# A change to a kernel

A Trainium2 kernel in raw Bass. Each change is traced through the code before it is run; then its result is given, and at the end why.

## The inputs

From the reference program:

~~~python
kernel_name = 'mk_decoder_postln_d1_seqx_r4_f02ba1'
~~~

The reference program's inputs, by name, type and shape:

~~~text
x: float32 [16, 256, 256]
ctx_1024: float32 [16, 256, 256]
itok_BxSx2_0_63: int32 [16, 256, 2]
L0_attn_qkv_weight: float32 [768, 256]
L0_attn_proj_weight: float32 [256, 256]
L0_attn_proj_bias: float32 [256]
L0_xattn_Wq: float32 [256, 256]
L0_xattn_Wk: float32 [256, 256]
L0_xattn_Wv: float32 [256, 256]
L0_xattn_Wo: float32 [256, 256]
L0_xattn_bo: float32 [256]
L0_ffn_U1: float32 [256, 64]
L0_ffn_V1: float32 [64, 1024]
L0_ffn_b1: float32 [1024]
L0_ffn_U2: float32 [1024, 64]
L0_ffn_V2: float32 [64, 256]
L0_ffn_b2: float32 [256]
~~~

## The kernel

This version passes the check below. Parts that the changes do not touch are left out, as marked.

~~~python
from contextlib import ExitStack
import numpy as np
import concourse.bass as bass
from concourse import mybir
F32 = mybir.dt.float32
F32R = mybir.dt.float32r
F16 = mybir.dt.float16
I32 = mybir.dt.int32
U32 = mybir.dt.uint32
ALU = mybir.AluOpType
ACT = mybir.ActivationFunctionType
AX = mybir.AxisListType
P = 128
B, T, C = 16, 256, 256
TT = T // P
CC = C // P
H1, D1 = 32, 8
G1 = P // D1
H2, D2 = 16, 16
PR = 2 * D2
TR = P // 2
SR = PR + D2
NB = 3
HEADS = [8 * c + 2 * e + 4 * s + f for c in range(CC) for e in range(2) for s in range(2) for f in range(2)]
NQ = 8
HC = 4
HP = 32
VW = P + G1
R, F = 64, 1024
FB = 512
NFB = B * T // FB
NF = F // P
SCALE = float(D2) ** -0.5
LN_EPS = 1e-5
DEN_EPS = 1e-15
MAX_UNIT = 256.0
MAX_CLAMP = 1.6e7
MAGIC = 1.5 * 2.0 ** 23
TWO_PI = 2 * np.pi
PI_A = 6.28125
PI_B = float(np.float32(np.float32((TWO_PI - PI_A) * 2 ** 20).round() / 2 ** 20))
PI_C = float(np.float32(TWO_PI - PI_A - PI_B))
HALF_PI = float(np.float32(np.pi / 2))
PI_LOW = 3.1415925
def wait(eng, sem, value):
    if not isinstance(value, int) or value > 0:
        eng.wait_ge(sem, value)
def build(nc, a):
    ctx = ExitStack()
    with ctx:
        def sb(name, shape, dt=F32):
            return ctx.enter_context(nc.sbuf_tensor(name, shape, dt))
        def pb(name, shape, dt=F32):
            return ctx.enter_context(nc.psum_tensor(name, shape, dt))
        def sem(name):
            return ctx.enter_context(nc.semaphore(name))
        def parts(name, shape):
            return sb(name + "_h", shape, F32R), sb(name + "_l", shape, F32R)
# ... lines 59 to 66 left out
        w_d2 = parts("w_d2", [P, C])
        w_u1 = sb("w_u1", [P, CC, 2 * R])
        w_u2 = sb("w_u2", [P, NF, R])
# ... lines 70 to 77 left out
        minus_half = sb("minus_half", [P, TT])
# ... lines 79 to 93 left out
        xs_fm = parts("xs_fm", [P, CC, T])
# ... lines 95 to 100 left out
        lin_tm = sb("lin_tm", [P, TT, C])
# ... lines 102 to 129 left out
        att_raw = sb("att_raw", [P, CC, T])
        y2 = sb("y2", [P, TT, C])
        stage_d2 = y2[:, 0]
        st2 = sb("st2", [P, TT, 6])
        mv2 = sb("mv2", [P, TT, 2])
        ve2 = sb("ve2", [P, TT])
        rs2 = sb("rs2", [P, TT])
        x2_tm = sb("x2_tm", [P, TT, C])
        x2_fm = sb("x2_fm", [P, CC, T])
        p_hi = sb("p_hi", [P, T], F32R)
        gel = early.rearrange("p (g t) -> p g t", t=FB)
        qf_fm = [t[:].rearrange("p c t -> p (c t)") for t in xs_fm]
        x2_blk = x_tm
        y3 = x_fm
        st3 = sb("st3", [P, 2, TT, 6])
        mv3 = sb("mv3", [P, 2, TT, 2])
        ve3 = sb("ve3", [P, 2, TT])
        nm3 = sb("nm3", [P, 2, TT])
        rs3 = sb("rs3", [P, 2, TT])
        y_out = c_fm
        SC = [pb(f"SC{i}", [P, HC, T]) for i in range(2)]
        FR = [pb(f"FR{i}", [P, 512]) for i in range(2)]
        BK = [pb(f"BK{i}", [P, 512]) for i in range(2)]
        s_stage = [sem(f"s_stage{i}") for i in range(10)]
        s_early_const = sem("s_early_const")
        s_w_rest = sem("s_w_rest")
        s_b_p1, s_b_o2, s_b_ff2 = sem("s_b_p1"), sem("s_b_o2"), sem("s_b_ff2")
        s_pos = sem("s_pos")
# ... lines 158 to 167 left out
        s_x2_in = [sem(f"s_x2_in{i}") for i in range(2)]
        s_out = [sem(f"s_out{i}") for i in range(2)]
# ... lines 170 to 176 left out
        s_x1_hi, s_p_hi, s_qf_hi = sem("s_x1_hi"), sem("s_p_hi"), sem("s_qf_hi")
# ... lines 178 to 183 left out
        s_wo_mm, s_x2t_mm, s_p_mm = map(sem, ("s_wo_mm", "s_x2t_mm", "s_p_mm"))
        s_h_mm, s_u2_mm, s_ff_mm = map(sem, ("s_h_mm", "s_u2_mm", "s_ff_mm"))
        s_q1_ev, s_kv1_ev, s_k2_ev, s_v2_ev, s_vk_ev, s_lin_ev = map(
            sem, ("s_q1_ev", "s_kv1_ev", "s_k2_ev", "s_v2_ev", "s_vk_ev", "s_lin_ev"))
        s_lint_ev, s_proj_ev, s_x1t_ev, s_q2_ev = map(sem, ("s_lint_ev", "s_proj_ev", "s_x1t_ev", "s_q2_ev"))
        s_max, s_shift_ev, s_exp = map(sem, ("s_max", "s_shift_ev", "s_exp"))
        s_pvc_ev, s_pvd_ev = sem("s_pvc_ev"), sem("s_pvd_ev")
        s_att_ev, s_attt_ev, s_wo_ev, s_x2t_ev, s_p_ev = map(
            sem, ("s_att_ev", "s_attt_ev", "s_wo_ev", "s_x2t_ev", "s_p_ev"))
        s_gelu, s_qf_ev, s_y3 = map(sem, ("s_gelu", "s_qf_ev", "s_y3"))
        s_q_part, s_k_part = sem("s_q_part"), sem("s_k_part")
        s_q_rot, s_k_rot = sem("s_q_rot"), sem("s_k_rot")
        s_k_rope, s_q_rope = sem("s_k_rope"), sem("s_q_rope")
        s_lin_den = sem("s_lin_den")
        s_shift_part, s_shift = sem("s_shift_part"), sem("s_shift")
        s_rden2 = sem("s_rden2")
        s_st1, s_mv1, s_ve1 = sem("s_st1"), sem("s_mv1"), sem("s_ve1")
        s_st2, s_mv2, s_ve2 = sem("s_st2"), sem("s_mv2"), sem("s_ve2")
        s_st3, s_mv3, s_ve3 = sem("s_st3"), sem("s_mv3"), sem("s_ve3")
        s_rs1, s_rs2, s_rs3 = sem("s_rs1"), sem("s_rs2"), sem("s_rs3")
        s_mr1 = sem("s_mr1")
        s_xb, s_x1, s_x1b, s_x2, s_x2b, s_y = map(sem, ("s_xb", "s_x1", "s_x1b", "s_x2", "s_x2b", "s_y"))
        s_apart = sem("s_apart")
        def wait_apart(eng, sem, value):
            wait(eng, sem, value)
            eng.sem_inc(s_apart, 1)
        N_W_REST = 5
        N_K_DMA, N_Q_DMA = 4, 2
        def on(i):
            return 0 <= i < B
        LAST = B - 1
        S1_GROUPS = (0, 2, 1, 3)
        def flat(ap):
            return ap.rearrange("p a b -> p (a b)")
# ... lines 218 to 223 left out
        N_STAGED = [16, 16, 16, 16, 16, 16, 16, 16, 32, 32]
        KV1, KV1_C1, Q1, K2, V2, P1, Q2, O2, V1, DD2 = range(10)
        N_DVE_LO = 6
        SA, SB = SC
# ... lines 228 to 231 left out
        def _(sp):
            def load_x_fm(m):
                wait(sp, s_xs, m - 1)
                sp.dma_start(x_fm[:, m % 2], a["x_fm"][m]).then_inc(s_x_fm[m % 2], 16)
            def load_x_tm(m):
                wait(sp, s_proj_ev, m - 1)
                sp.dma_start(x_tm[:, m % 2], a["x_tm"][m]).then_inc(s_x_tm[m % 2], 16)
            def load_c(m):
                wait(sp, s_cs, m - 1)
                sp.dma_start(c_fm[:, m % 2], a["c_fm"][m]).then_inc(s_c_fm[m % 2], 16)
            def place_k(n):
                sp.wait_ge(s_k_rope, n + 1)
                wait(sp, s_s2_mm, NQ * (n - 2))
                for e in range(2):
                    for s in range(2):
# ... lines 247 to 251 left out
            def place_q(n):
                sp.wait_ge(s_q_rope, n + 1)
                grp = q_grp[n % NB][:].rearrange("p (c e) t -> p e c t", e=2)
                for s in range(2):
                    src, dst = TR * s + PR, TR * s
                    sp.dma_start(grp[dst:dst + PR, 1], grp[src:src + PR, 0]).then_inc(s_q_placed[n % NB], 16)
            def stage_in(k, dst, name):
                sp.dma_start(dst, a[name]).then_inc(s_stage[k], 16)
# ... lines 260 to 290 left out
            def tables_in(lo, hi, done):
                for i, dst in enumerate((cos_t, sin_t)):
                    sp.dma_start(dst[:, lo:hi], a["rope"][i].rearrange("c h f n -> (c h f) n")[:, lo:hi].unsqueeze(0)
                                 .broadcast_to([8, D2, hi - lo])).then_inc(done, 16)
            def tables_of_pair(k):
                tables_in((2 * k + 2) * T, (2 * k + 4) * T, s_tab_in[k % 2])
            tables_in(0, 2 * T, s_tab_first)
            def keep(q):
                sp.wait_ge(s_x2b, q + 1)
                sp.dma_start(a["x2"][q], x2b[:, q % 2]).then_inc(s_x2_out[q % 2], 16)
# ... lines 301 to 335 left out
            def fetch(i, h):
                sp.dma_start(x2_blk[:, h], a["x2"][bass.ds(2 * i + h, 1)].rearrange("o p t c -> (o p) t c")
                             ).then_inc(s_x2_in[h], 16)
            def ffn_block(i, more=True):
                for h in range(2):
                    if more:
                        sp.wait_ge(s_y3, 2 * i + h + 1)
                        fetch(i + 1, h)
                for h in range(2):
                    sp.wait_ge(s_y, 4 * i + 2 * h + 2)
                    sp.dma_start(a["out"][bass.ds(2 * i + h, 1)].rearrange("o p t c -> (o p) t c"),
                                 y_out[:, h]).then_inc(s_out[h], 16)
            sp.wait_ge(s_proj_ev, B)
            for h in range(2):
                sp.wait_ge(s_x2_out[h], 16)
                fetch(0, h)
            keep(LAST - 1)
            keep(LAST)
            for h in range(2):
# ... lines 355 to 358 left out
            for h in range(2):
                sp.wait_ge(s_out[h], 16 * NFB)
        @block.gpsimd
        def _(pool):
            def split_in(m, src, dst, loaded, used, s_hi, s_lo):
                pool.wait_ge(loaded[m % 2], 16 * (m // 2 + 1))
                for done, count in used:
                    wait(pool, done, count)
                hi, lo, x = flat(dst[0][:]), flat(dst[1][:]), flat(src[:, m % 2])
                pool.tensor_scalar(hi, x, 1.0, 0.0, ALU.mult, ALU.add).then_inc(s_hi, 1)
                pool.wait_ge(s_hi, m + 1)
                pool.tensor_tensor(lo, x, hi.bitcast(F32), ALU.subtract).then_inc(s_lo, 1)
            def split_x(m):
                split_in(m, x_fm, xs_fm, s_x_fm, ((s_kv1_mm, 2 * m), (s_q1_mm, m)), s_x_hi, s_xs)
            def split_c(m):
                split_in(m, c_fm, cs_fm, s_c_fm, ((s_v2_mm, m), (s_k2_mm, m)), s_c_hi, s_cs)
            def residual_bias(m):
                pool.wait_ge(s_x_tm[m % 2], 16 * (m // 2 + 1))
                if m == 0:
                    pool.wait_ge(s_b_p1, 16)
                pool.tensor_tensor(x_tm[:, m % 2], x_tm[:, m % 2], b_p1[:].unsqueeze(1).broadcast_to([P, TT, C]),
                                   ALU.add).then_inc(s_xb, 1)
            def rope_k(n):
                cos, sin = (t[:, n * T:(n + 1) * T].unsqueeze(1).broadcast_to([P, CC, T]) for t in (cos_t, sin_t))
# ... lines 383 to 386 left out
                pool.wait_ge(s_k2_ev, n + 1)
                pool.tensor_tensor(k_cos[:], k16[:], cos, ALU.mult).then_inc(s_k_part, 1)
                pool.wait_ge(s_k_rot, n + 1)
                pool.tensor_tensor(k_sin[:], k_rot[:], sin, ALU.mult).then_inc(s_k_part, 1)
                if n >= 1:
                    for e in range(2):
                        pool.wait_ge(s_k_placed[(n - 1) % NB][e], 16 * N_K_DMA * ((n - 1) // NB + 1))
                pool.wait_ge(s_k_part, 2 * n + 2)
                pool.tensor_tensor(k_rope[:], k_cos[:], k_sin[:], ALU.add).then_inc(s_k_rope, 1)
            def rope_q(n):
                cos, sin = (t[:, n * T:(n + 1) * T].unsqueeze(1).broadcast_to([P, CC, T]) for t in (cos_t, sin_t))
# ... lines 398 to 405 left out
            def att_scale(p):
                pool.wait_ge(s_rden2, p + 1)
                out = flat(lin_tm[:]).rearrange("p (q b u d) -> p q b u d", q=2, b=T // HP, u=2)
                for half in range(2):
                    part = slice(2 * half, 2 * half + 2)
                    pool.tensor_tensor(out[:, :, :, half], o_tok[:, part, :, 0:D2],
                                       rden2[:, part].unsqueeze(3).broadcast_to([P, 2, T // HP, D2]), ALU.mult
                                       ).then_inc(s_att_ev, 1)
            def att_lo(p):
                pool.wait_ge(s_att_hi, p + 1)
                pool.wait_ge(s_att_raw, p + 1)
                pool.tensor_tensor(flat(att_fm[1][:]), flat(att_raw[:]), flat(att_fm[0][:]).bitcast(F32), ALU.subtract
                                   ).then_inc(s_attt_ev, 1)
            def rstd1(n):
                if n == 0:
                    pool.wait_ge(s_half, 1)
                pool.wait_ge(s_ve1, 2 * n + 2)
                pool.tensor_tensor(rs1[:], ve1[:], minus_half[:], ALU.pow).then_inc(s_rs1, 1)
                pool.wait_ge(s_rs1, n + 1)
                pool.tensor_tensor(mr1[:], nm1[:], rs1[:], ALU.mult).then_inc(s_mr1, 1)
            def residual2(n):
                pool.wait_ge(s_x1, 2 * n + 2)
                if n == 0:
                    pool.wait_ge(s_b_o2, 16)
                wait(pool, s_wo_ev, n - 2)
                pool.tensor_tensor(x1b[:, n % NB], x1_tm[:], b_o2[:].unsqueeze(1).broadcast_to([P, TT, C]),
                                   ALU.add).then_inc(s_x1b, 1)
            def norm2(q):
                pool.wait_ge(s_ve2, 2 * q + 2)
                pool.tensor_tensor(rs2[:], ve2[:], minus_half[:], ALU.pow).then_inc(s_rs2, 1)
                pool.wait_ge(s_rs2, q + 1)
                wait(pool, s_x2t_mm, q)
                for t in range(TT):
                    pool.tensor_scalar(x2_tm[:, t], y2[:, t], nm2[:, t:t + 1], rs2[:, t:t + 1],
                                       ALU.add, ALU.mult).then_inc(s_x2, 1)
            def keep_x2(q):
                pool.wait_ge(s_x2, 2 * q + 2)
                if q == 0:
                    pool.wait_ge(s_b_ff2, 16)
                wait(pool, s_x2_out[q % 2], 16 * (q // 2))
                pool.tensor_tensor(x2b[:, q % 2], x2_tm[:],
                                   b_ff2[:].unsqueeze(1).broadcast_to([P, TT, C]), ALU.add).then_inc(s_x2b, 1)
# ... lines 448 to 480 left out
            def weights_lo(k, done):
                pool.wait_ge(s_w_hi, k + 1)
                src, hi, lo = split[k]
                pool.tensor_tensor(lo, src, hi.bitcast(F32), ALU.subtract).then_inc(done, 1)
            split_x(1)
            residual_bias(0)
# ... lines 487 to 514 left out
            def norm3(i):
                for h in range(2):
                    pool.wait_ge(s_ve3, 4 * i + 2 * h + 2)
                    pool.tensor_tensor(rs3[:, h], ve3[:, h], minus_half[:], ALU.pow).then_inc(s_rs3, 1)
                    wait_apart(pool, s_rs3, 2 * i + h + 1)
                    if not isinstance(i, int) or i > 0:
                        wait_apart(pool, s_out[h], 16 * i)
                    for t in range(TT):
                        pool.tensor_scalar(y_out[:, h, t], y3[:, h, t], nm3[:, h, t:t + 1], rs3[:, h, t:t + 1],
                                           ALU.add, ALU.mult).then_inc(s_y, 1)
            norm3(0)
            with pool.Fori(1, NFB) as i:
                norm3(i)
        @block.scalar
        def _(act):
            act.dma_start(freq[:], a["freq"]).then_inc(s_pos, 16)
            act.dma_start(c_fm[:, 0], a["c_fm"][0]).then_inc(s_c_fm[0], 16)
            for k, name in ((K2, "w_k2"), (V2, "w_v2")):
                act.dma_start(split[k][0], a[name]).then_inc(s_stage[k], 16)
            act.dma_start(ident16[:], a["ident16"]).then_inc(s_w_rest, 16)
            act.dma_start(b_p1[:], a["b_p1"].unsqueeze(0).broadcast_to([P, C])).then_inc(s_b_p1, 16)
            def weights_hi(k):
                act.wait_ge(s_stage[k], N_STAGED[k])
                src, hi, _ = split[k]
                act.activation(hi, src, ACT.Copy).then_inc(s_w_hi, 1)
            for k in (KV1, KV1_C1, Q1, K2, V2):
                weights_hi(k)
            act.wait_ge(s_ang, 8)
            act.activation(tab[:, 0], red[:, 1], ACT.Sin).then_inc(s_tab, 1)
            act.activation(tab[:, 1], red[:, 0], ACT.Sin).then_inc(s_tab, 1)
            act.activation(tab[:, 2], red[:, 0], ACT.Sin, scale=-1.0).then_inc(s_tab, 1)
            act.wait_ge(s_ones, 1)
            def ev_q1(m):
                act.wait_ge(s_q1_mm, m + 1)
                act.activation(q1_fm[:].rearrange("p c t -> p (c t)"), BK[0][:], ACT.Relu).then_inc(s_q1_ev, 1)
            def ev_kv1(m, t, src):
                act.wait_ge(s_kv1_mm, 2 * m + t + 1)
                act.activation(kv1_tm[:, t, :, 0:P], src[:].rearrange("p (c e) -> p c e", e=P),
                               ACT.Relu).then_inc(s_kv1_ev, 1)
            def ev_v2(n, src=BK[0]):
                if n == 0:
                    act.wait_ge(s_v_ones, NB)
                act.wait_ge(s_v2_mm, n + 1)
                act.activation(v_aug[n % NB][:, :, :, 0:D2],
                               src[:].rearrange("p (t h d) -> p t h d", t=TT, h=H2),
                               ACT.Copy).then_inc(s_v2_ev, 1)
            def ev_k2(n, src=FR[0]):
                act.wait_ge(s_k2_mm, n + 1)
                wait(act, s_k_rope, n)
                act.activation(flat(k16[:]), src[:], ACT.Copy).then_inc(s_k2_ev, 1)
            def ev_q2(n, src=FR[0]):
                act.wait_ge(s_q2_mm, n + 1)
                wait(act, s_q_rope, n)
                act.activation(flat(q16[:]), src[:], ACT.Copy).then_inc(s_q2_ev, 1)
            def ev_shift(b):
                act.wait_ge(s_shift_mm, b + 1)
                act.activation(q_grp[b % NB][TR + PR:P], shift_t16[TR + PR:P].unsqueeze(1).broadcast_to([PR, HC, T]),
                               ACT.Copy).then_inc(s_shift_ev, 1)
            def ev_lint(m, src=FR[0]):
                act.wait_ge(s_lint_mm, m + 1)
                act.activation(flat(lin_fm[0][:]), src[:], ACT.Copy).then_inc(s_lin_hi, 1)
            def norm1(n):
                act.wait_ge(s_mr1, n + 1)
                wait(act, s_x1b, n)
                for t in range(TT):
                    act.activation(x1_tm[:, t], y1[:, t], ACT.Identity, bias=mr1[:, t:t + 1],
                                   scale=rs1[:, t:t + 1]).then_inc(s_x1, 1)
            def ev_att(p):
                act.wait_ge(s_att_raw, p + 1)
                wait(act, s_wo_mm, p)
                act.activation(flat(att_fm[0][:]), flat(att_raw[:]), ACT.Copy).then_inc(s_att_hi, 1)
            def ev_x1(n, src=FR[0]):
                act.wait_ge(s_x1t_mm, n + 1)
                act.activation(flat(x1_fm[0][:]), src[:], ACT.Copy).then_inc(s_x1_hi, 1)
            def ev_x2t(q):
                act.wait_ge(s_x2t_mm, q + 1)
                act.activation(x2_fm[:].rearrange("p c t -> p (c t)"), FR[1][:], ACT.Copy).then_inc(s_x2t_ev, 1)
            def ev_p(q):
                act.wait_ge(s_p_mm, q + 1)
                wait(act, s_p_ev, q)
                act.activation(p_hi[R:P], FR[1][R:P, 0:T], ACT.Copy).then_inc(s_p_hi, 1)
                act.activation(p_fm[0:R, q * T:(q + 1) * T], FR[1][0:R, 0:T], ACT.Copy).then_inc(s_p_hi, 1)
# ... lines 597 to 693 left out
            act.preload_act_table(ACT.Gelu_apprx_tanh)
            act.sem_inc(s_gelu, 4)
            def gelu(i, f):
                if not isinstance(i, int) or i > 0:
                    act.wait_ge(s_u2_mm, NF * i - NF + f + 1)
                act.wait_ge(s_h_mm, NF * i + f + 1)
                act.activation(gel[:, f], SC[f % 4 // 2][:].rearrange("p h t -> p (h t)")[
                    :, FB * (f % 2):FB * (f % 2) + FB], ACT.Gelu_apprx_tanh,
                    bias=b_ff1[:, f:f + 1]).then_inc(s_gelu, 1)
            def ev_qf(i):
                act.wait_ge(s_u2_mm, NF * i + NF)
                act.activation(qf_fm[0][:], FR[0][:], ACT.Copy).then_inc(s_qf_hi, 1)
            act.wait_ge(s_pv_mm, NQ * B - 2)
            for f in range(4):
                gelu(0, f)
            act.wait_ge(s_pv_mm, NQ * B)
            gelu(0, 4)
            ev_att(LAST)
            for f in range(5, NF):
                gelu(0, f)
            ev_x2t(LAST - 1)
            ev_p(LAST - 1)
            for f in range(4):
                gelu(1, f)
            ev_qf(0)
            for f in range(4, NF):
                gelu(1, f)
            ev_x2t(LAST)
            ev_p(LAST)
            with act.Fori(2, NFB) as i:
                for f in range(4):
                    gelu(i, f)
                ev_qf(i - 1)
                for f in range(4, NF):
                    gelu(i, f)
            ev_qf(NFB - 1)
        @block.vector
        def _(dve):
            dve.memset(shift16[:].bitcast(F32), 0.0).then_inc(s_zeros, 1)
            for i in range(NB):
                dve.memset(q_grp[i][:].bitcast(F32), 0.0).then_inc(s_q_zeros, 1)
            dve.wait_ge(s_pos, 16 * 3)
            dve.tensor_copy(ang[:], pos[:]).then_inc(s_ang, 1)
            dve.wait_ge(s_ang, 1)
            dve.tensor_scalar(ang[:], ang[:], freq[:, 0:1], None, ALU.mult).then_inc(s_ang, 1)
            dve.wait_ge(s_ang, 2)
            for k, quarter in enumerate((0.0, 0.25)):
                ins = dve.tensor_scalar(turns[:, k], ang[:], 1.0 / TWO_PI, quarter, ALU.mult, ALU.add)
            ins.then_inc(s_ang, 1)
            dve.wait_ge(s_ang, 3)
            dve.tensor_scalar(turns[:], turns[:], MAGIC, -MAGIC, ALU.add, ALU.add).then_inc(s_ang, 1)
            dve.wait_ge(s_ang, 4)
            dve.scalar_tensor_tensor(red[:], turns[:], -PI_A, ang[:].unsqueeze(1).broadcast_to([P, 2, T]),
                                     ALU.mult, ALU.add).then_inc(s_ang, 1)
            dve.wait_ge(s_ang, 5)
            dve.scalar_tensor_tensor(red[:], turns[:], -PI_B, red[:], ALU.mult, ALU.add).then_inc(s_ang, 1)
            def weights_lo(k):
                dve.wait_ge(s_w_hi, k + 1)
                src, hi, lo = split[k]
                dve.tensor_tensor(lo, src, hi.bitcast(F32), ALU.subtract).then_inc(s_w_lo, 1)
            weights_lo(KV1)
            dve.wait_ge(s_ang, 6)
            dve.scalar_tensor_tensor(red[:], turns[:], -PI_C, red[:], ALU.mult, ALU.add).then_inc(s_ang, 1)
            weights_lo(KV1_C1)
            dve.wait_ge(s_ang, 7)
            dve.tensor_scalar(red[:, 0], red[:, 0], PI_LOW, -PI_LOW, ALU.min, ALU.max)
            dve.tensor_scalar(red[:, 1], red[:, 1], HALF_PI, None, ALU.add).then_inc(s_red, 1)
            dve.wait_ge(s_red, 1)
            dve.tensor_scalar(red[:, 1], red[:, 1], PI_LOW, -PI_LOW, ALU.min, ALU.max).then_inc(s_ang, 1)
# ... lines 763 to 766 left out
            def vk(n, src=FR[1]):
                dve.wait_ge(s_vk_mm, n + 1)
                dve.tensor_tensor(vk_sb[:], src[:, 0:CC * VW].rearrange("p (c e) -> p c e", c=CC),
                                  vk_mask[:].unsqueeze(1).broadcast_to([P, CC, VW]), ALU.mult).then_inc(s_vk_ev, 1)
            def lin(n, src=FR):
                den = [src[t][:, 0:CC * VW].rearrange("p (c e) -> p c e", c=CC) for t in range(TT)]
                for t in range(TT):
                    dve.wait_ge(s_lin_mm, 2 * n + t + 1)
                    dve.tensor_scalar(den1[:, t], den[t][:, :, P:VW], DEN_EPS, None, ALU.add).then_inc(s_lin_den, 1)
                dve.wait_ge(s_lin_den, 3 * n + 2)
                dve.reciprocal(rden1[:], den1[:]).then_inc(s_lin_den, 1)
# ... lines 778 to 785 left out
            def turn_halves(dst, src, s_rot):
                dve.stream_shuffle(dst[:].bitcast(U32), src[:].bitcast(U32), [i ^ (D2 // 4) for i in range(32)]
                                   ).then_inc(s_rot, 1)
            def k_halves(n):
                dve.wait_ge(s_k2_ev, n + 1)
                turn_halves(k_rot, k16, s_k_rot)
# ... lines 792 to 799 left out
            def q_halves(n):
                dve.wait_ge(s_q2_ev, n + 1)
                turn_halves(rot, q16, s_q_rot)
# ... lines 803 to 810 left out
            def rope_q_sum(n):
                wait(dve, s_s2_mm, NQ * (n - 2))
                dve.wait_ge(s_q_part, 2 * n + 2)
                dve.tensor_tensor(q_grp[n % NB][:].rearrange("p (c e) t -> p e c t", e=2)[:, 0], q_cos[:], q_sin[:],
                                  ALU.add).then_inc(s_q_rope, 1)
            def lint(n, src=FR[0]):
                dve.wait_ge(s_lin_hi, n + 1)
                dve.tensor_tensor(flat(lin_fm[1][:]), src[:], flat(lin_fm[0][:]).bitcast(F32), ALU.subtract
                                  ).then_inc(s_lint_ev, 1)
            def add1(n, src=FR[1]):
                dve.wait_ge(s_proj_mm, n + 1)
                dve.wait_ge(s_xb, n + 1)
                wait(dve, s_x1, 2 * n)
                dve.tensor_tensor(y1[:], src[:].rearrange("p (t c) -> p t c", t=TT), x_tm[:, n % 2], ALU.add
                                  ).then_inc(s_proj_ev, 1)
            def stats(y, ready, st, s_st, mv, s_mv, base):
                dve.wait_ge(*ready)
                for t in range(TT):
                    dve.bn_stats(st[:, t], y[:, t]).then_inc(s_st, 1)
                for t in range(TT):
                    wait_apart(dve, s_st, base + t + 1)
                    dve.bn_aggr(mv[:, t], st[:, t]).then_inc(s_mv, 1)
                dve.wait_ge(s_mv, base + TT)
            def stats1(n):
                stats(y1, (s_proj_ev, n + 1), st1, s_st1, mv1, s_mv1, 2 * n)
                dve.tensor_scalar(ve1[:], mv1[:, :, 1], LN_EPS, None, ALU.add).then_inc(s_ve1, 1)
                dve.tensor_scalar(nm1[:], mv1[:, :, 0], -1.0, None, ALU.mult).then_inc(s_ve1, 1)
            def ev_x1(n, src=FR[0]):
                dve.wait_ge(s_x1_hi, n + 1)
                dve.tensor_tensor(flat(x1_fm[1][:]), src[:], flat(x1_fm[0][:]).bitcast(F32), ALU.subtract
                                  ).then_inc(s_x1t_ev, 1)
            def ev_p(p):
                dve.wait_ge(s_p_hi, 2 * p + 2)
                dve.tensor_tensor(p_fm[R:P, p * T:(p + 1) * T], FR[1][R:P, 0:T], p_hi[R:P].bitcast(F32),
                                  ALU.subtract).then_inc(s_p_ev, 1)
            def row_max(b, c, src=SA):
                t, q = c % TT, S1_GROUPS[c // TT]
                dve.wait_ge(s_s1_mm, NQ * b + c + 1)
                dve.tensor_reduce(nmax[:, t, :, 2 * q:2 * q + 2], src[:].rearrange("p (s f) t -> p s f t", s=2),
                                  AX.X, ALU.max, negate=True).then_inc(s_max, 1)
# ... lines 851 to 860 left out
            def ev_shift(b):
                dve.wait_ge(s_shift_mm, b + 1)
                dve.tensor_copy(q_grp[b % NB][PR:2 * PR], shift_t16[PR:2 * PR].unsqueeze(1).broadcast_to([PR, HC, T])
                                ).then_inc(s_shift_ev, 1)
            def turn_pv(b, half):
                dve.wait_ge(s_pv_mm, NQ * b + NQ // 2 * (half + 1))
                dve.transpose(o_tok[:, 2 * half:2 * half + 2].rearrange("p q b r -> p (q b r)"), BK[half][:]
                              ).then_inc((s_pvc_ev, s_pvd_ev)[half], 1)
            def att_norm(p):
                dve.wait_ge(s_pvc_ev, p + 1)
                dve.wait_ge(s_pvd_ev, p + 1)
                dve.reciprocal(rden2[:], o_tok[:, :, :, D2]).then_inc(s_rden2, 1)
            def att_turn(p):
                dve.wait_ge(s_att_ev, 2 * p + 2)
                wait(dve, s_attt_ev, p)
                dve.transpose(flat(att_raw[:]), flat(lin_tm[:])).then_inc(s_att_raw, 1)
            def add2(p, src=BK[1]):
                dve.wait_ge(s_wo_mm, p + 1)
                dve.wait_ge(s_x1b, p + 1)
                wait(dve, s_x2, 2 * p)
                dve.tensor_tensor(y2[:], src[:].rearrange("p (t c) -> p t c", t=TT), x1b[:, p % NB], ALU.add
                                  ).then_inc(s_wo_ev, 1)
            def stats2(p):
                stats(y2, (s_wo_ev, p + 1), st2, s_st2, mv2, s_mv2, 2 * p)
                dve.tensor_scalar(ve2[:], mv2[:, :, 1], LN_EPS, None, ALU.add).then_inc(s_ve2, 1)
                dve.tensor_scalar(nm2[:], mv2[:, :, 0], -1.0, None, ALU.mult).then_inc(s_ve2, 1)
# ... lines 887 to 977 left out
            turn_pv(LAST, 0)
            add2(LAST - 1, FR[0])
            turn_pv(LAST, 1)
            att_norm(LAST)
            stats2(LAST - 1)
            att_turn(LAST)
            ev_p(LAST - 1)
            add2(LAST)
            stats2(LAST)
            def ffn_block(i):
                dve.wait_ge(s_qf_hi, i + 1)
                dve.tensor_tensor(qf_fm[1][:], FR[0][:], qf_fm[0][:].bitcast(F32), ALU.subtract
                                  ).then_inc(s_qf_ev, 1)
                for h in range(2):
                    dve.wait_ge(s_ff_mm, 2 * i + h + 1)
                    dve.wait_ge(s_x2_in[h], 16 * (i + 1))
                    if not isinstance(i, int) or i > 0:
                        dve.wait_ge(s_y, 4 * i - 2 + 2 * h)
                    dve.tensor_tensor(y3[:, h], BK[h][:].rearrange("p (t c) -> p t c", t=TT), x2_blk[:, h], ALU.add
                                      ).then_inc(s_y3, 1)
                for h in range(2):
                    stats(y3[:, h], (s_y3, 2 * i + h + 1), st3[:, h], s_st3, mv3[:, h], s_mv3, 4 * i + 2 * h)
                    dve.tensor_scalar(ve3[:, h], mv3[:, h, :, 1], LN_EPS, None, ALU.add).then_inc(s_ve3, 1)
                    dve.tensor_scalar(nm3[:, h], mv3[:, h, :, 0], -1.0, None, ALU.mult).then_inc(s_ve3, 1)
            ffn_block(0)
            ev_p(LAST)
            with dve.Fori(1, NFB) as i:
                ffn_block(i)
        @block.tensor
        def _(pe):
            def product(out, lhs, rhs, chunks=range(CC)):
                for c in chunks:
                    for k, (i, j) in enumerate(((0, 0), (0, 1), (1, 0))):
                        mm = pe.matmul(out, lhs(i, c), rhs(j, c), start=(c + k == 0), stop=(c + k == CC + 1))
                return mm
            def feature_major(out, w, col, x):
                for o in range(CC):
                    mm = product(out[:, o * T:(o + 1) * T],
                                 lambda i, c: w[i][:, c, col + o * P:col + (o + 1) * P], lambda i, c: x[i][:, c])
                return mm
            def q1(m):
                if m >= 3:
                    pe.wait_ge(s_v2_ev, m - 1)
                feature_major(BK[0], w_q1, 0, xs_fm).then_inc(s_q1_mm, 1)
            def kv1(m, t, out):
                if t == 0:
                    pe.wait_ge(s_xs, m + 1)
                    if m >= 3:
                        pe.wait_ge(s_proj_ev, m)
                product(out[:], lambda i, c: xs_fm[i][:, c, t * P:(t + 1) * P],
                        lambda i, c: w_kv1[i][:, c]).then_inc(s_kv1_mm, 1)
# ... lines 1029 to 1037 left out
            def project(dst, src, w, t):
                return product(dst[:, t * C:(t + 1) * C], lambda i, c: src[i][:, c, t * P:(t + 1) * P],
                               lambda i, c: w[i][:, c])
            def k2(n, out=FR[0]):
                pe.wait_ge(s_cs, n + 1)
                if on(n + 1) and n >= 2:
                    pe.wait_ge(s_kv1_ev, 2 * (n + 1) + 2)
                feature_major(out, w_k2, 0, cs_fm).then_inc(s_k2_mm, 1)
            def v2(n, out=BK[0]):
                if n >= 2:
                    pe.wait_ge(s_pvc_ev, n - 1)
                for t in range(TT):
                    mm = project(out, cs_fm, w_v2, t)
                mm.then_inc(s_v2_mm, 1)
            def vk(m, out=FR[1]):
                pe.wait_ge(s_kv1_ev, 2 * m + 2)
                for c in range(CC):
                    for t in range(TT):
                        mm = pe.matmul(out[:, c * VW:(c + 1) * VW], kv1_tm[:, t, c, 0:P], kv1_tm[:, t, CC + c],
                                       start=(t == 0), stop=(t == TT - 1))
                mm.then_inc(s_vk_mm, 1)
# ... lines 1059 to 1070 left out
            def turn(dst, src, done):
                for c in range(CC):
                    for t in range(TT):
                        mm = pe.transpose(dst[:, c * T + t * P:c * T + (t + 1) * P], src[:, t, c * P:(c + 1) * P],
                                          ident[:])
                mm.then_inc(done, 1)
            def lin_t(m, out=FR[0]):
                pe.wait_ge(s_lin_ev, 2 * m + 2)
                turn(out, lin_tm, s_lint_mm)
            def proj1(m, out=FR[1]):
                pe.wait_ge(s_lint_ev, m + 1)
                for t in range(TT):
                    mm = project(out, lin_fm, w_p1, t)
                mm.then_inc(s_proj_mm, 1)
            def x1_t(n, out=FR[0]):
                pe.wait_ge(s_x1, 2 * n + 2)
                if n >= 2:
                    pe.wait_ge(s_k2_ev, n + 1)
                turn(out, x1_tm, s_x1t_mm)
            def q2(n, out=FR[0]):
                pe.wait_ge(s_x1t_ev, n + 1)
                feature_major(out, w_q2, 0, x1_fm).then_inc(s_q2_mm, 1)
# ... lines 1093 to 1155 left out
            def wo(p, out=BK[1]):
                if p == 0:
                    pe.wait_ge(s_qo_lo, 2)
                pe.wait_ge(s_attt_ev, p + 1)
                for t in range(TT):
                    mm = project(out, att_fm, w_o2, t)
                mm.then_inc(s_wo_mm, 1)
            def x2_t(q):
                pe.wait_ge(s_x2, 2 * q + 2)
                if on(q + 5):
                    pe.wait_ge(s_vk_ev, q + 6)
                elif q + 5 == B:
                    pe.wait_ge(s_proj_ev, B)
                else:
                    pe.wait_ge(s_p_ev, q)
                turn(FR[1], x2_tm, s_x2t_mm)
            def p_ff(q):
                pe.wait_ge(s_x2t_ev, q + 1)
                for c in range(CC):
                    mm = pe.matmul(FR[1][:, 0:T], w_u1[:, c], x2_fm[:, c], start=(c == 0), stop=(c == CC - 1))
                mm.then_inc(s_p_mm, 1)
# ... lines 1177 to 1330 left out
            def h_ff(i, f):
                wait_apart(pe, s_gelu, NF * i + f + 1)
                out = SC[f % 4 // 2][:].rearrange("p h t -> p (h t)")[:, FB * (f % 2):FB * (f % 2) + FB]
                for k in range(2):
                    mm = pe.matmul(out, w_v1[k][:, f * P:(f + 1) * P], p_fm[:, bass.ds(i * FB, FB)],
                                   start=(k == 0), stop=(k == 1))
                mm.then_inc(s_h_mm, 1)
            def h_ff4(i, half):
                for f in range(4 * half, 4 * half + 4):
                    h_ff(i, f)
            def u2_ff4(i, half):
                if half == 0 and isinstance(i, int) and i == 0:
                    pe.wait_ge(s_wo_ev, LAST)
                elif half == 0:
                    pe.wait_ge(s_qf_ev, i)
                for f in range(4 * half, 4 * half + 4):
                    wait_apart(pe, s_gelu, NF * i + f + 5)
                    pe.matmul(FR[0][R * (f % 2):R * (f % 2) + R, :], w_u2[:, f], gel[:, f],
                              start=(f < 2), stop=(f >= NF - 2)).then_inc(s_u2_mm, 1)
            def v2_ff(i):
                pe.wait_ge(s_qf_ev, i + 1)
                for h in range(2):
                    if not isinstance(i, int) or i > 0:
                        pe.wait_ge(s_y3, 2 * i + h - 1)
                    else:
                        pe.wait_ge((s_pvc_ev, s_wo_ev)[h], B)
                    for t in range(TT):
                        tok = slice((2 * h + t) * P, (2 * h + t + 1) * P)
                        for k, (a_, b_) in enumerate(((0, 0), (0, 1), (1, 0))):
                            mm = pe.matmul(BK[h][:, t * C:(t + 1) * C], qf_fm[a_][:, tok], w_d2[b_][:],
                                           start=(k == 0), stop=(k == 2))
                    mm.then_inc(s_ff_mm, 1)
            def ffn_block(i):
                pe.wait_ge(s_p_ev, 2 * i + 2)
                h_ff4(i, 0)
                u2_ff4(i - 1, 1)
                h_ff4(i, 1)
                v2_ff(i - 1)
                u2_ff4(i, 0)
            pe.wait_ge(s_p_ev, 2)
            pe.wait_ge(s_exp, NQ * B - 1)
            h_ff(0, 0)
            h_ff(0, 1)
            pv(LAST, 6)
            pv(LAST, 7)
            h_ff(0, 2)
            h_ff(0, 3)
            h_ff4(0, 1)
            x2_t(LAST - 1)
            u2_ff4(0, 0)
            p_ff(LAST - 1)
            wo(LAST)
            pe.wait_ge(s_p_ev, 4)
            h_ff4(1, 0)
            u2_ff4(0, 1)
            h_ff4(1, 1)
            v2_ff(0)
            x2_t(LAST)
            u2_ff4(1, 0)
            p_ff(LAST)
            with pe.Fori(2, NFB) as i:
                ffn_block(i)
            u2_ff4(NFB - 1, 1)
            v2_ff(NFB - 1)
def kernel(**inputs):
    import concourse.bacc as bacc
    from concourse.bass_utils import run_bass_kernel_spmd
    def chunks(w):
        return np.ascontiguousarray(w.reshape(-1, P, w.shape[1]).transpose(1, 0, 2))
    get = {k: np.asarray(v) for k, v in inputs.items()}
    x, c = get["x"], get["ctx_1024"]
    rows, heads = np.arange(P), np.arange(G1)
    vk_mask = np.concatenate([rows[:, None] // D1 == rows[None] // D1, rows[:, None] // D1 == heads[None]], 1)
    shift_rows = np.zeros((PR, NQ, T), np.float16)
    for i in range(NQ):
        shift_rows[D2 + i, i] = MAX_UNIT
        shift_rows[D2 + NQ + i, i] = 1.0
    by_group = [D2 * h + d for h in HEADS for d in range(D2)]
    by_turned = [D2 * HEADS[HC * (2 * half + q) + k] + d
                 for q in range(2) for k in range(HC) for half in range(2) for d in range(D2)]
    inv_freq = np.float32(1.0) / np.float32(100.0) ** (np.arange(0, 8, 2, dtype=np.float32) / np.float32(8))
    arrays = {
        "x_fm": x.reshape(B, T, CC, P).transpose(0, 3, 2, 1),
        "c_fm": c.reshape(B, T, CC, P).transpose(0, 3, 2, 1),
        "x_tm": x.reshape(B, TT, P, C).transpose(0, 2, 1, 3),
        "pos": get["itok_BxSx2_0_63"].transpose(2, 0, 1),
        "w_kv1": chunks(get["L0_attn_qkv_weight"].T[:, C:]).reshape(P, -1),
        "w_q1": chunks(get["L0_attn_qkv_weight"].T[:, :C]).reshape(P, -1),
        "w_p1": chunks(get["L0_attn_proj_weight"].T).reshape(P, -1),
        "w_q2": chunks(get["L0_xattn_Wq"].T).reshape(P, -1),
        "w_k2": chunks(get["L0_xattn_Wk"].T).reshape(P, -1),
        "w_v2": chunks(get["L0_xattn_Wv"].T[:, by_group]).reshape(P, -1),
        "w_o2": chunks(get["L0_xattn_Wo"].T[by_turned]).reshape(P, -1),
        "w_u1": chunks(get["L0_ffn_U1"]),
        "w_v1": get["L0_ffn_V1"],
        "w_u2": chunks(get["L0_ffn_U2"]),
        "w_d2": get["L0_ffn_V2"],
        "b_ff1": get["L0_ffn_b1"].reshape(NF, P).T,
        "b_p1": get["L0_attn_proj_bias"],
        "b_o2": get["L0_xattn_bo"],
        "b_ff2": get["L0_ffn_b2"],
        "ident": np.eye(P, dtype=np.float32),
        "ident16": np.eye(P, dtype=np.float16),
        "vk_mask": vk_mask.astype(np.float32),
        "shift_rows": shift_rows.reshape(PR, -1),
        "freq": np.tile(np.repeat(inv_freq, B), 2).reshape(P, 1).astype(np.float32),
    }
    arrays = {k: np.ascontiguousarray(v) for k, v in arrays.items()}
    nc = bacc.Bacc("TRN2", target_bir_lowering=False, num_devices=1)
    aps = {k: nc.dram_tensor(f"in_{k}", v.shape, mybir.dt.from_np(v.dtype), kind="ExternalInput").ap()
           for k, v in arrays.items()}
    aps["rope"] = nc.dram_tensor("rope_tables", (2, 2, 2, 4, B * T), F16, kind="Internal").ap()
    aps["x2"] = nc.dram_tensor("x2_kept", (B, P, TT, C), F32, kind="Internal").ap()
    aps["out"] = nc.dram_tensor("out_0", (B, P, TT, C), F32, kind="ExternalOutput").ap()
    build(nc, aps)
    r = run_bass_kernel_spmd(nc, [{f"in_{k}": v for k, v in arrays.items()}], core_ids=[0])
    out = r.results[0]["out_0"]
    return np.ascontiguousarray(out.transpose(0, 2, 1, 3)).reshape(B, T, C)
~~~

## The check

Each version is built for the chip and then run in the instruction-level simulator with its race detector on. The run must end, and the outputs must be finite and agree with the reference within bounds. A version can fail by a data race, a semaphore race, a deadlock, NaN or inf, wrong values, a read of memory that it has not written, or a refusal by the build. The simulator fills memory that was never written with NaN and refuses most reads of bytes that still belong to an earlier tile.

## Change 1, to the kernel above

~~~diff
--- before.py
+++ after.py
@@ -138,13 +138,16 @@
         x2_fm = sb("x2_fm", [P, CC, T])
         p_hi = sb("p_hi", [P, T], F32R)
         gel = early.rearrange("p (g t) -> p g t", t=FB)
-        qf_fm = [t[:].rearrange("p c t -> p (c t)") for t in xs_fm]
+        qf_fm = xs_fm[0][:].rearrange("p c t -> p (c t)")
+        q_sum = att_raw[0:R].rearrange("p c t -> p (c t)")
+        q_up = lin_tm[0:R].rearrange("p t c -> p (t c)")
         x2_blk = x_tm
         y3 = x_fm
         st3 = sb("st3", [P, 2, TT, 6])
         mv3 = sb("mv3", [P, 2, TT, 2])
         ve3 = sb("ve3", [P, 2, TT])
         nm3 = sb("nm3", [P, 2, TT])
+        mr3 = sb("mr3", [P, 2, TT])
         rs3 = sb("rs3", [P, 2, TT])
         y_out = c_fm
         SC = [pb(f"SC{i}", [P, HC, T]) for i in range(2)]
@@ -190,7 +193,7 @@
         s_pvc_ev, s_pvd_ev = sem("s_pvc_ev"), sem("s_pvd_ev")
         s_att_ev, s_attt_ev, s_wo_ev, s_x2t_ev, s_p_ev = map(
             sem, ("s_att_ev", "s_attt_ev", "s_wo_ev", "s_x2t_ev", "s_p_ev"))
-        s_gelu, s_qf_ev, s_y3 = map(sem, ("s_gelu", "s_qf_ev", "s_y3"))
+        s_gelu, s_q_up, s_q_sum, s_qf_ev, s_y3 = map(sem, ("s_gelu", "s_q_up", "s_q_sum", "s_qf_ev", "s_y3"))
         s_q_part, s_k_part = sem("s_q_part"), sem("s_k_part")
         s_q_rot, s_k_rot = sem("s_q_rot"), sem("s_k_rot")
         s_k_rope, s_q_rope = sem("s_k_rope"), sem("s_q_rope")
@@ -201,7 +204,7 @@
         s_st2, s_mv2, s_ve2 = sem("s_st2"), sem("s_mv2"), sem("s_ve2")
         s_st3, s_mv3, s_ve3 = sem("s_st3"), sem("s_mv3"), sem("s_ve3")
         s_rs1, s_rs2, s_rs3 = sem("s_rs1"), sem("s_rs2"), sem("s_rs3")
-        s_mr1 = sem("s_mr1")
+        s_mr1, s_mr3 = sem("s_mr1"), sem("s_mr3")
         s_xb, s_x1, s_x1b, s_x2, s_x2b, s_y = map(sem, ("s_xb", "s_x1", "s_x1b", "s_x2", "s_x2b", "s_y"))
         s_apart = sem("s_apart")
         def wait_apart(eng, sem, value):
@@ -523,8 +526,17 @@
                         pool.tensor_scalar(y_out[:, h, t], y3[:, h, t], nm3[:, h, t:t + 1], rs3[:, h, t:t + 1],
                                            ALU.add, ALU.mult).then_inc(s_y, 1)
             norm3(0)
-            with pool.Fori(1, NFB) as i:
+            with pool.Fori(1, NFB - 1) as i:
                 norm3(i)
+            i = NFB - 1
+            for h in range(2):
+                pool.wait_ge(s_ve3, 4 * i + 2 * h + 2)
+                pool.tensor_tensor(rs3[:, h], ve3[:, h], minus_half[:], ALU.pow).then_inc(s_rs3, 1)
+                pool.wait_ge(s_rs3, 2 * i + h + 1)
+                pool.tensor_tensor(mr3[:, h], nm3[:, h], rs3[:, h], ALU.mult).then_inc(s_mr3, 1)
+            pool.wait_ge(s_out[1], 16 * i)
+            pool.tensor_scalar(y_out[:, 1, 0], y3[:, 1, 0], nm3[:, 1, 0:1], rs3[:, 1, 0:1],
+                               ALU.add, ALU.mult).then_inc(s_y, 1)
         @block.scalar
         def _(act):
             act.dma_start(freq[:], a["freq"]).then_inc(s_pos, 16)
@@ -700,9 +712,15 @@
                 act.activation(gel[:, f], SC[f % 4 // 2][:].rearrange("p h t -> p (h t)")[
                     :, FB * (f % 2):FB * (f % 2) + FB], ACT.Gelu_apprx_tanh,
                     bias=b_ff1[:, f:f + 1]).then_inc(s_gelu, 1)
-            def ev_qf(i):
-                act.wait_ge(s_u2_mm, NF * i + NF)
-                act.activation(qf_fm[0][:], FR[0][:], ACT.Copy).then_inc(s_qf_hi, 1)
+            def ev_up(i, cols=slice(0, FB), last=0):
+                act.wait_ge(s_u2_mm, NF * i + NF + NF * last)
+                if not isinstance(i, int) or i + last > 0:
+                    act.wait_ge(s_q_sum, i + last)
+                act.activation(q_up[:, cols], FR[last][R:P, 0:cols.stop - cols.start], ACT.Copy).then_inc(s_q_up, 1)
+            def ev_qf(i, cols=slice(0, FB)):
+                wait(act, s_ff_mm, 2 * i)
+                act.wait_ge(s_q_sum, i + 1)
+                act.activation(qf_fm[0:R, cols], q_sum[:, cols], ACT.Copy).then_inc(s_qf_hi, 1)
             act.wait_ge(s_pv_mm, NQ * B - 2)
             for f in range(4):
                 gelu(0, f)
@@ -715,18 +733,42 @@
             ev_p(LAST - 1)
             for f in range(4):
                 gelu(1, f)
+            ev_up(0)
+            gelu(1, 4)
+            gelu(1, 5)
             ev_qf(0)
-            for f in range(4, NF):
-                gelu(1, f)
+            gelu(1, 6)
+            gelu(1, 7)
             ev_x2t(LAST)
             ev_p(LAST)
-            with act.Fori(2, NFB) as i:
+            with act.Fori(2, NFB - 1) as i:
                 for f in range(4):
                     gelu(i, f)
+                ev_up(i - 1)
+                gelu(i, 4)
+                gelu(i, 5)
                 ev_qf(i - 1)
-                for f in range(4, NF):
-                    gelu(i, f)
-            ev_qf(NFB - 1)
+                gelu(i, 6)
+                gelu(i, 7)
+            i = NFB - 1
+            for f in range(4):
+                gelu(i, f)
+            ev_up(i - 1)
+            gelu(i, 4)
+            ev_qf(i - 1)
+            for f in range(5, NF):
+                gelu(i, f)
+            ev_up(i, slice(0, T))
+            ev_qf(i, slice(0, T))
+            ev_up(i, slice(T, FB), last=1)
+            act.wait_ge(s_q_sum, NFB + 1)
+            act.activation(qf_fm[0:R, T:FB], q_sum[:, T:FB], ACT.Copy).then_inc(s_qf_hi, 1)
+            for h, rows in enumerate((range(TT), (1,))):
+                act.wait_ge(s_mr3, h + 1)
+                act.wait_ge(s_out[h], 16 * (NFB - 1))
+                for t in rows:
+                    act.activation(y_out[:, h, t], y3[:, h, t], ACT.Identity, bias=mr3[:, h, t:t + 1],
+                                   scale=rs3[:, h, t:t + 1]).then_inc(s_y, 1)
         @block.vector
         def _(dve):
             dve.memset(shift16[:].bitcast(F32), 0.0).then_inc(s_zeros, 1)
@@ -984,25 +1026,53 @@
             ev_p(LAST - 1)
             add2(LAST)
             stats2(LAST)
+            def sum_q(i, cols=slice(0, FB), last=0):
+                wait_apart(dve, s_q_up, i + 1 + last)
+                if not isinstance(i, int) or i > 0:
+                    wait_apart(dve, s_qf_hi, i)
+                dve.tensor_tensor(q_sum[:, cols], FR[last][0:R, 0:cols.stop - cols.start], q_up[:, cols], ALU.add).then_inc(s_q_sum, 1)
+            def ev_qf(i, cols=slice(0, FB), last=0):
+                dve.wait_ge(s_q_sum, i + 1 + last)
+                dve.wait_ge(s_qf_hi, i + 1 + last)
+                dve.tensor_tensor(qf_fm[R:P, cols], q_sum[:, cols], qf_fm[0:R, cols].bitcast(F32), ALU.subtract
+                                  ).then_inc(s_qf_ev, 1)
+            def add3(i, h):
+                dve.wait_ge(s_ff_mm, 2 * i + h + 1)
+                dve.wait_ge(s_x2_in[h], 16 * (i + 1))
+                if not isinstance(i, int) or i > 0:
+                    dve.wait_ge(s_y, 4 * i - 2 + 2 * h)
+                dve.tensor_tensor(y3[:, h], BK[h][:].rearrange("p (t c) -> p t c", t=TT), x2_blk[:, h], ALU.add
+                                  ).then_inc(s_y3, 1)
+            def stats3(i, h):
+                stats(y3[:, h], (s_y3, 2 * i + h + 1), st3[:, h], s_st3, mv3[:, h], s_mv3, 4 * i + 2 * h)
+                dve.tensor_scalar(ve3[:, h], mv3[:, h, :, 1], LN_EPS, None, ALU.add).then_inc(s_ve3, 1)
+                dve.tensor_scalar(nm3[:, h], mv3[:, h, :, 0], -1.0, None, ALU.mult).then_inc(s_ve3, 1)
             def ffn_block(i):
-                dve.wait_ge(s_qf_hi, i + 1)
-                dve.tensor_tensor(qf_fm[1][:], FR[0][:], qf_fm[0][:].bitcast(F32), ALU.subtract
-                                  ).then_inc(s_qf_ev, 1)
-                for h in range(2):
-                    dve.wait_ge(s_ff_mm, 2 * i + h + 1)
-                    dve.wait_ge(s_x2_in[h], 16 * (i + 1))
-                    if not isinstance(i, int) or i > 0:
-                        dve.wait_ge(s_y, 4 * i - 2 + 2 * h)
-                    dve.tensor_tensor(y3[:, h], BK[h][:].rearrange("p (t c) -> p t c", t=TT), x2_blk[:, h], ALU.add
-                                      ).then_inc(s_y3, 1)
-                for h in range(2):
-                    stats(y3[:, h], (s_y3, 2 * i + h + 1), st3[:, h], s_st3, mv3[:, h], s_mv3, 4 * i + 2 * h)
-                    dve.tensor_scalar(ve3[:, h], mv3[:, h, :, 1], LN_EPS, None, ALU.add).then_inc(s_ve3, 1)
-                    dve.tensor_scalar(nm3[:, h], mv3[:, h, :, 0], -1.0, None, ALU.mult).then_inc(s_ve3, 1)
+                sum_q(i)
+                ev_qf(i)
+                add3(i, 0)
+                add3(i, 1)
+                stats3(i, 0)
+                stats3(i, 1)
+            dve.wait_ge(s_attt_ev, B)
             ffn_block(0)
             ev_p(LAST)
-            with dve.Fori(1, NFB) as i:
+            with dve.Fori(1, NFB - 2) as i:
                 ffn_block(i)
+            sum_q(NFB - 2)
+            ev_qf(NFB - 2)
+            add3(NFB - 2, 0)
+            add3(NFB - 2, 1)
+            stats3(NFB - 2, 0)
+            sum_q(NFB - 1, slice(0, T))
+            ev_qf(NFB - 1, slice(0, T))
+            stats3(NFB - 2, 1)
+            sum_q(NFB - 1, slice(T, FB), last=1)
+            ev_qf(NFB - 1, slice(T, FB), last=1)
+            add3(NFB - 1, 0)
+            add3(NFB - 1, 1)
+            stats3(NFB - 1, 0)
+            stats3(NFB - 1, 1)
         @block.tensor
         def _(pe):
             def product(out, lhs, rhs, chunks=range(CC)):
@@ -1342,31 +1412,43 @@
                 if half == 0 and isinstance(i, int) and i == 0:
                     pe.wait_ge(s_wo_ev, LAST)
                 elif half == 0:
-                    pe.wait_ge(s_qf_ev, i)
+                    pe.wait_ge(s_q_sum, i)
                 for f in range(4 * half, 4 * half + 4):
                     wait_apart(pe, s_gelu, NF * i + f + 5)
                     pe.matmul(FR[0][R * (f % 2):R * (f % 2) + R, :], w_u2[:, f], gel[:, f],
                               start=(f < 2), stop=(f >= NF - 2)).then_inc(s_u2_mm, 1)
+            def u2_half(h):
+                i = NFB - 1
+                if h == 0:
+                    pe.wait_ge(s_q_sum, i)
+                else:
+                    pe.wait_ge(s_p_ev, B)
+                for f in range(NF):
+                    pe.wait_ge(s_gelu, NF * i + f + 5)
+                    pe.matmul(FR[h][R * (f % 2):R * (f % 2) + R, 0:T], w_u2[:, f], gel[:, f, h * T:(h + 1) * T],
+                              start=(f < 2), stop=(f >= NF - 2)).then_inc(s_u2_mm, 1)
+            def v2_half(i, h):
+                if not isinstance(i, int) or i > 0:
+                    pe.wait_ge(s_y3, 2 * i + h - 1)
+                else:
+                    pe.wait_ge((s_pvc_ev, s_wo_ev)[h], B)
+                for t in range(TT):
+                    tok = slice((2 * h + t) * P, (2 * h + t + 1) * P)
+                    for k in range(2):
+                        mm = pe.matmul(BK[h][:, t * C:(t + 1) * C], qf_fm[:, tok], w_d2[k][:],
+                                       start=(k == 0), stop=(k == 1))
+                mm.then_inc(s_ff_mm, 1)
             def v2_ff(i):
                 pe.wait_ge(s_qf_ev, i + 1)
                 for h in range(2):
-                    if not isinstance(i, int) or i > 0:
-                        pe.wait_ge(s_y3, 2 * i + h - 1)
-                    else:
-                        pe.wait_ge((s_pvc_ev, s_wo_ev)[h], B)
-                    for t in range(TT):
-                        tok = slice((2 * h + t) * P, (2 * h + t + 1) * P)
-                        for k, (a_, b_) in enumerate(((0, 0), (0, 1), (1, 0))):
-                            mm = pe.matmul(BK[h][:, t * C:(t + 1) * C], qf_fm[a_][:, tok], w_d2[b_][:],
-                                           start=(k == 0), stop=(k == 2))
-                    mm.then_inc(s_ff_mm, 1)
+                    v2_half(i, h)
             def ffn_block(i):
                 pe.wait_ge(s_p_ev, 2 * i + 2)
                 h_ff4(i, 0)
                 u2_ff4(i - 1, 1)
                 h_ff4(i, 1)
+                u2_ff4(i, 0)
                 v2_ff(i - 1)
-                u2_ff4(i, 0)
             pe.wait_ge(s_p_ev, 2)
             pe.wait_ge(s_exp, NQ * B - 1)
             h_ff(0, 0)
@@ -1384,14 +1466,22 @@
             h_ff4(1, 0)
             u2_ff4(0, 1)
             h_ff4(1, 1)
-            v2_ff(0)
             x2_t(LAST)
             u2_ff4(1, 0)
+            v2_ff(0)
             p_ff(LAST)
-            with pe.Fori(2, NFB) as i:
+            with pe.Fori(2, NFB - 1) as i:
                 ffn_block(i)
-            u2_ff4(NFB - 1, 1)
-            v2_ff(NFB - 1)
+            pe.wait_ge(s_p_ev, B)
+            h_ff4(NFB - 1, 0)
+            u2_ff4(NFB - 2, 1)
+            h_ff4(NFB - 1, 1)
+            v2_ff(NFB - 2)
+            u2_half(0)
+            u2_half(1)
+            for h in range(2):
+                pe.wait_ge(s_qf_ev, NFB + h)
+                v2_half(NFB - 1, h)
 def kernel(**inputs):
     import concourse.bacc as bacc
     from concourse.bass_utils import run_bass_kernel_spmd
~~~

### Trace

1. The hunks, in the diff's order.
 a. Names: `qf_fm` becomes one view of `xs_fm[0]`. `q_sum` is a view of `att_raw[0:R]`, `q_up` a view of `lin_tm[0:R]`, both [64, 512]. `mr3` is new, [128, 2, 2].
 b. Semaphores: `s_q_up`, `s_q_sum` and `s_mr3` are new.
 c. Pool: the loop ends at block 6. Block 7 is unrolled: `rs3` and `mr3` for both halves, then only `y_out[:, 1, 0]`, with one `s_y` increment.
 d. ACT: `ev_up` copies `FR[last][R:P]` to `q_up`, and `ev_qf` writes `qf_fm[0:R]`. Block 7 is peeled and runs by column halves. Three `y_out` tiles are written here, each incrementing `s_y`.
 e. DVE: `sum_q`, `ev_qf` (writes `qf_fm[R:P]`), `add3`, `stats3`, a wait on `s_attt_ev`, and blocks 6 and 7 peeled.
 f. PE: `u2_ff4` waits on `s_q_sum`. `u2_half` uses FR[0] and FR[1], `v2_half` has two products, `u2_ff4(i, 0)` moves before `v2_ff(i - 1)`, and block 7 is peeled.

2. Constants: NFB = 16·256/512 = 8, NF = 8, B = 16, R = 64. `mr3` itself holds 16 bytes per partition, which is small.

3. Are the new operands legal? `ev_up` reads PSUM partitions 64–127 and writes SBUF 0–63 on ScalarE. `sum_q` has one PSUM and one SBUF input. `ev_qf` on DVE has two SBUF inputs, both starting at partition 0, and writes from partition 64. The Trainium skill's VectorE page warns about two SBUF inputs starting in different quadrants; here they start in the same one. All PSUM accesses are fp32. `u2_half` writes 256 columns inside one bank. Nothing is refused here.

4. Is the arithmetic right? Previously the even-f and odd-f partial sums sat in rows 0–63 and 64–127 and were both contracted with `w_d2`, which requires `w_d2` to hold the 64 rows twice. The staging count `N_STAGED[DD2]` = 32 means two DMAs, which fits. Now rows 0–63 hold hi and rows 64–127 hold lo of the sum, giving (hi+lo)·w_h + (hi+lo)·w_l over k = 0, 1. The value agrees, and includes lo·w_l as well.

5. Who still uses the aliased memory? `lin_tm` is last read by `att_turn(LAST)`. ACT passes `ev_att(LAST)`, which waits `s_att_raw` ≥ 16, before `ev_up(0)`, so the read is over. `att_raw` is last read by `ev_att(LAST)` and `att_lo(LAST)`; `dve.wait_ge(s_attt_ev, B)` precedes `sum_q(0)`, and `att_lo` itself waits for `s_att_hi`. Both are closed.

6. Is FR[0] recycled safely? `u2_ff4(i, 0)` waits `s_q_sum` ≥ i. `sum_q(i-1)` waits `s_q_up` ≥ i, so both readers of FR[0] have finished. For i = 1 the wait is 1; for i = 4 it is 4; `u2_half(0)` waits 7. FR[1]: `u2_half(1)` waits `s_p_ev` ≥ 16, which `ev_p(LAST)` on DVE gives after its read, itself after ACT's two `s_p_hi` increments. Closed.

7. Are `q_up`, `q_sum` and `qf_fm` recycled safely? `ev_up(i)` waits `s_q_sum` ≥ i, so the old `q_up` has been read. `sum_q(i)` waits `s_qf_hi` ≥ i, so ACT has read the old `q_sum`; DVE's own earlier read is covered by its `s_ff_mm` waits in `add3(i-1, h)`, since `s_qf_ev` released PE for those products. ACT's `ev_qf(i)` waits `s_ff_mm` ≥ 2i, so `v2_ff(i-1)` is finished. The DVE write of `qf_fm[R:P]` follows through `s_qf_hi`.

8. The tail counts. `s_u2_mm`: 56 after block 6, 64 after `u2_half(0)`, 72 after `u2_half(1)`. `ev_up(7)` waits 64; with `last=1` it waits 72. `s_q_sum` reaches 7, 8, 9: the last ACT copy waits 9. `s_qf_hi` and `s_qf_ev` likewise reach 9, and PE waits 8 and 9 for the two halves. `s_gelu` ends at 4 + 64 = 68, and `u2_half` waits 56 + 7 + 5 = 68. The counts agree.

9. Can the engines block one another? In middle block i = 4, PE runs h(4,0–3), u2(3,4–7), h(4,4–7), then u2(4,0–3), which waits `s_q_sum` ≥ 4. That needs `ev_up(3)`, which needs `s_u2_mm` 32, already issued by PE. ACT reaches `ev_up(3)` after gelu(4,3), whose h product precedes it. `ev_qf(3)` needs `s_ff_mm` 6, from `v2_ff(2)` one block earlier. In block 1, `x2_t(LAST)` waits for `s_x2` 32, from work on DVE and Pool ahead of the feed-forward part. In the tail `stats3(6,1)` follows DVE `ev_qf(7)`, which needs ACT's copy, which needs `s_ff_mm` 14; `v2_ff(6)` needs only `s_qf_ev` 7 and `s_y3` 12. No cycle.

10. Normalization in block 7: `mr3 = nm3·rs3`, and ACT's `y3·rs3 + mr3` equals `(y3 + nm3)·rs3`. `s_mr3` ≥ h+1 covers `rs3` too, since Pool waited `s_rs3` first. `y_out[:, h]` waits `s_out[h]` ≥ 112 on each writing engine: ACT for both halves, Pool for half 1. Closed.

11. Who increments `s_y` in block 7? After blocks 0–6 it stands at 28, from Pool alone. In block 7 ACT gives (0,0), (0,1), (1,1); Pool gives (1,0). DVE's waits in `add3(7, h)` are 26 and 28, both before any block 7 increment is possible, since those need `stats3(7, ·)` later on the same queue. These close.

12. SP's waits remain `sp.wait_ge(s_y, 4 * i + 2 * h + 2)`: for i = 7, h = 0 that is 30, then `dma_start(... y_out[:, h])`. Lines 355–358, which call `ffn_block`, are left out, but no hunk touches SP, the printed body is its only shown store of `out`, and SP ends with `s_out[h]` ≥ 128, eight stores per half. Can 30 be reached other than by (0,0) and (0,1)? Pool's (1,0) needs `s_ve3` ≥ 32, `s_rs3` ≥ 16 and `s_out[1]` ≥ 112. None of these depends on ACT's (0,0) or (0,1): `stats3(7,1)` follows `stats3(7,0)` on DVE without waiting for an `s_y` above 28.

13. So (0,0) from ACT plus (1,0) from Pool also makes 30 while ACT still writes `y_out[:, 0, 1]`. Two engines' unordered increments can meet one wait. On the same path the store may read `y_out[:, 0, 1]` unordered with its write. ACT may usually be ahead in time, as its half 0 is released earlier, but nothing orders it. The wait of 32 needs all four increments and is sound.

14. Weighing: the data path, counts and recycling close. The open fault is the wait at 30 on `s_y`, met by ACT's two increments or by one of ACT and one of Pool. It exists in the program's ordering whatever the timing, so a race detector is expected to report it as a semaphore race; the data race on `y_out[:, 0, 1]` is its consequence and ranks second. The forecast is a failure by semaphore race in the last block.

Verdict before the run: it fails with a semaphore race (chance of passing: 9 in 100).

### Result

The version failed with a semaphore race.

~~~text
SemaphoreRace: SP (I-489) waits for semaphore $239 s_y >= 30, which can be met by Activation (I-2478) (incremented it to 29), Activation (I-2479) (incremented it to 30) and also by Activation (I-2478) (incremented it to 29), Pool (I-1367) (incremented it to 31): on hardware the wait may pass after either.
~~~

## Trying a fix

Step 13 found it: SP's wait at 30 is met by Activation's I-2478 and I-2479, the two half 0 tiles, or by I-2478 and Pool's I-1367, tile (1,0). Pool's increment must follow both Activation increments; a Pool wait at 30 supplies that order.

~~~diff
--- before.py
+++ after.py
@@ -536,4 +536,5 @@
                 pool.tensor_tensor(mr3[:, h], nm3[:, h], rs3[:, h], ALU.mult).then_inc(s_mr3, 1)
             pool.wait_ge(s_out[1], 16 * i)
+            pool.wait_ge(s_y, 4 * i + 2)
             pool.tensor_scalar(y_out[:, 1, 0], y3[:, 1, 0], nm3[:, 1, 0:1], rs3[:, 1, 0:1],
                                ALU.add, ALU.mult).then_inc(s_y, 1)
~~~

With Pool held at 30, only Activation's two half 0 increments can raise 28 to 30; Activation's third follows in its queue, and Pool's comes after its wait. The wait at 32 still needs all four. Both `mr3` halves are computed before the new wait, and Activation's half 0 needs nothing later from Pool, so no cycle arises. No space or count changes. The remaining risk is a hidden fault in the rewritten tail. Chance of passing: 90 in 100.

The patched version passed the check.

The pass bears out that, in the simulator, Pool's wait at 30 removes the second way to meet SP's wait; nothing on a chip is settled. The fault is cured, but tile (1,0) now waits for Activation's half 0, though it reads none of it. "Pool's increment must follow both Activation increments" is too strong: following SP's wait, or counting on a semaphore of its own, would also do.

## Why change 1 failed

The rule that decides the case is the message's: a wait may not be met by either of two different sets of unordered increments. An increment that the wait did not count is safe when it is ordered after the wait or after the increments that it counted.

Before the change Pool alone incremented `s_y`, in tile order, so 30 meant both half 0 tiles. On a chip the store could read `y_out[:, 0, 1]` before ACT has written it: the Trainium skill's architecture page says engines are independent and unsynced access to one memory is a real hazard. No run on silicon was made.

The trace in hindsight. Steps 12 and 13 decided it, and they hold. The data race on `y_out[:, 0, 1]` named as a consequence is not in the message; in the patched version the wait at 30 covers both half 0 tiles. Step 12 rested partly on left-out lines for the last `ffn_block` call, and the message's SP wait at 30 bears it out. The passing run supports steps 3 to 10 in the simulator only. The message names the half 0 increments of step 11 by ACT and counts them from 28.

To carry over. When some producers of a counted semaphore move to another engine, recheck every wait on it, including waits the diff leaves alone: an intermediate count identifies particular tiles only if no other tile's increment can be counted before theirs.
